# Macaron transformer block: NF4 gated feed-forward, causal rotary attention, feed-forward again

A Trainium2 kernel in raw Bass, and a series of changes to it. Each change is traced through the code, then its result is given.

The kernel runs a half-weighted gated feed-forward pass, causal attention with rotary embedding, and the feed-forward pass again, on explicit per-engine instruction streams. In the first pass Pool, ACT and DVE expand NF4 codes unit by unit, PE turns each unit in PSUM banks 4 and 5, and ACT and DVE split it into high and low parts in `wT[u]`, which `spill` and `reload` move through DRAM for later use. `gate_up` and `down` multiply those parts, and `silu`, `hidden`, `hs_hi` and `hs_lo` form the operands between them. Attention walks eight groups of four heads by a shared plan that Pool, ACT, DVE and PE follow, with side work rotating over PSUM banks 5 to 7. Counting semaphores order the engines against each other, several of them starting from a credit such as `CREDIT = 2`.

## The inputs

The reference program's inputs, by name, type and shape:

~~~text
L0_attn_hidden_states: float32 [1, 1024, 512]
L0_attn_qkv_w: float32 [512, 1536]
L0_attn_qkv_b: float32 [1536]
L0_attn_out_w: float32 [512, 512]
L0_attn_out_b: float32 [512]
L0_ffn_gate_q: int32 [1792, 512]
L0_ffn_gate_absmax: float32 [14336]
L0_ffn_up_q: int32 [1792, 512]
L0_ffn_up_absmax: float32 [14336]
L0_ffn_down_q: int32 [512, 1792]
L0_ffn_down_absmax: float32 [14336]
~~~

## The kernel

This version passes the check below. Parts that the changes do not touch are left out, as marked.

~~~python
from contextlib import ExitStack
import concourse.bass as bass
from concourse import mybir
from concourse.alu_op_type import AluOpType as ALU
ACT = mybir.ActivationFunctionType
AX = mybir.AxisListType
F32 = mybir.dt.float32
F32R = mybir.dt.float32r
BF16 = mybir.dt.bfloat16
I32 = mybir.dt.int32
P = 128
BANK = 512
HALF = 512
NF4_BLOCK = 64
HEADS = 32
EPS = 1e-5
MASKED = -66560.0 * 4
CREDIT = 2
NF4_LINES = {
    "n01": (0.30380716919898987, 1.1266502141952515),
    "n23": (0.1301555633544922, 0.12570475041866302),
    "n45": (0.09966795146465302, 0.014562468975782394),
# ... lines 23 to 28 left out
LINE_ORDER = ["p1011", "p1213", "n23", "n45", "p1415", "n01", "p89"]
LINE_SLOT = {name: n for n, name in enumerate(LINE_ORDER)}
LINES = len(LINE_ORDER)
MERGES = 6
def macaron_block(nc, x, qkv_w, qkv_b, out_w, out_b, gate_q, gate_absmax, up_q, up_absmax,
                  down_q, down_absmax, rope_cos, rope_sin, identity, out):
    S, E = x.shape[1], x.shape[2]
    M = gate_q.shape[0]
    ST = S // P
    HT = ST // 2
    KT = E // P
    MT = M // P
    DU = MT // 2
    UNITS = MT + DU
    CALL_UNITS = MT + 2 * DU
    D = E // HEADS
    GH = 4
    GROUPS = HEADS // GH
    GW = GH * D
    SLOT = 64
    KA = 3 * D
    KB = KA + 2
    with ExitStack() as top:
        def sem(name):
            return top.enter_context(nc.semaphore(name))
        def sb(ctx, name, shape, dt):
            return ctx.enter_context(nc.sbuf_tensor(name, shape, dt))
# ... lines 56 to 109 left out
        ps = top.enter_context(nc.psum_tensor("ps", [P, 8, BANK], F32))
        scratch = nc.dram_tensor("weights_split", (UNITS, P, 2, 1024), F32, kind="Internal").ap()
# ... lines 112 to 126 left out
        down_used = sem("down_used")
        gate_done = sem("gate_done")
        up_done = sem("up_done")
        silu_done = sem("silu_done")
        hid_done = sem("hid_done")
        hs_hi_ready = sem("hs_hi_ready")
        hs_ready = sem("hs_ready")
        x_updated = sem("x_updated")
        const_set = sem("const_set")
        maxima_set = sem("maxima_set")
        waits_passed = sem("waits_passed")
        norm_stats = sem("norm_stats")
        norm_moments = sem("norm_moments")
# ... lines 140 to 178 left out
        PV_STEPS = [(half, kt) for half in range(2) for kt in range((half + 1) * HT)]
        NPV = len(PV_STEPS)
        DIAG = [kt * P >= half * HALF for half, kt in PV_STEPS]
        NDIAG = sum(DIAG)
        def first_col(half, kt):
            return max(0, kt * P - half * HALF)
        MAX_TILES = []
# ... lines 186 to 191 left out
        NMAX = len(MAX_TILES)
        NMAX_LOW = len([tile for tile in MAX_TILES if tile[0] < HT])
        TURNS = [(operand, pair, half) for half in range(2) for operand in "kq" for pair in range(2)]
        TURNS += [("m", pair, half) for half in range(2) for pair in range(2)]
        SIDE_KINDS = ("turn", "max", "turn_ctx")
        SIDE_BANK, SIDE_BANKS, PV_BANK = 5, 3, 4
        TAIL, TAIL_STEPS = 8, 2
        SIDE_STEP = 3
        STEP_COLUMNS = 43
# ... lines 201 to 218 left out
        def group_plan(before, this, following):
            work = side_work() if following else [[]] * NPV
            plan = [("stack", 0, 1)] if following and not this else []
            for n in range(NPV):
                side = list(work[n])
                if this and n < TAIL_STEPS:
                    per = TAIL // TAIL_STEPS
                    side += [("max", k, 0) for k in range(NMAX - TAIL + n * per, NMAX - TAIL + (n + 1) * per)]
                    if n == TAIL_STEPS - 1:
                        side.append(("stack_max", 1, 0))
                if before and n == 1:
                    side.append(("turn_ctx", 1, -1))
                if this and n == HT + 2:
                    side.append(("turn_ctx", 0, 0))
# ... lines 233 to 253 left out
        def side_engine(kind, n):
            return "act" if kind == "turn" and n % 4 < 3 else "dve"
        def sides_of(plan):
            return [side_engine(kind, n) for kind, n, _ in plan if kind in SIDE_KINDS]
        LEAD_PLAN, FIRST_PLAN = group_plan(False, False, True), group_plan(False, True, True)
        BODY_PLAN, LAST_PLAN = group_plan(True, True, True), group_plan(True, True, False)
        END_PLAN = [("pv", NPV - 1, -1), ("take_ctx", 1, -1), ("turn_ctx", 1, -1)]
        def leading(g):
            return isinstance(g, int) and g < 0
        def wait_apart(eng, signal, count):
            eng.wait_ge(signal, count)
            eng.sem_inc(waits_passed, 1)
        def sides_before(g, engine=None):
            def of(plan):
                return len([e for e in sides_of(plan) if engine in (None, e)])
            if isinstance(g, int) and g <= 0:
                return of(LEAD_PLAN) * (g + 1)
            before = of(LEAD_PLAN) + of(FIRST_PLAN)
            if isinstance(g, int) and g == GROUPS:
                return before + of(BODY_PLAN) * (g - 2) + of(LAST_PLAN)
            return before + of(BODY_PLAN) * (g - 1)
# ... lines 275 to 285 left out
        FIRST_CONSTS, CONSTS = 3, 5
        def wait_unit_free(eng, call, n):
            if isinstance(n, int) and n >= MT + 2:
                eng.wait_ge(down_used, 2 * DU * call + n - MT - 1)
            elif isinstance(n, int) and n < 2 and call > 0:
                eng.wait_ge(down_used, 2 * DU * call + n - 1)
            else:
                eng.wait_ge(up_done, 2 * MT * call + 2 * n + 2)
        def reload_count(v):
            first = UNITS + (v - UNITS) % 2
            return (v - first) // 2 + 1
        def rope(eng, nat, biased, swapped, st, ready, steps):
            dst = nat[:, bass.ds(st, 1), :].rearrange("p a (h t d) -> p (a h) t d", t=2, d=D // 2)
            src = biased[:, :].rearrange("p (h t d) -> p h t d", t=2, d=D // 2)
            tmp = swapped[:, :].rearrange("p (h t d) -> p h t d", t=2, d=D // 2)
            cos, sin = (tab[:, bass.ds(st, 1), :].rearrange("p a (t d) -> p a t d", t=2)
                        .broadcast_to([P, HEADS, 2, D // 2]) for tab in (cos_t, sin_t))
            wait_apart(eng, *ready)
            eng.tensor_tensor(dst, src, cos, ALU.mult).then_inc(steps, 1)
            eng.tensor_tensor(tmp, src[:, :, ::-1, :], sin, ALU.mult).then_inc(steps, 1)
            wait_apart(eng, steps, 3 * st + 3)
            eng.tensor_tensor(dst, dst, tmp, ALU.add).then_inc(steps, 1)
        def take_turn(eng, n, u, bank):
            operand, pair, half = TURNS[n]
            dst = {"k": kT[u], "q": qT, "m": qTm[u]}[operand][:, pair, half * HALF:(half + 1) * HALF]
            if side_engine("turn", n) == "act":
                eng.activation(dst, ps[:, bank, :], ACT.Copy).then_inc(side_taken["act"], 1)
            else:
                eng.tensor_copy(dst, ps[:, bank, :]).then_inc(side_taken["dve"], 1)
        block = top.enter_context(nc.Block())
        @block.sync
        def _(sp):
# ... lines 318 to 328 left out
            def spill(s, u):
                sp.wait_ge(lo_ready, s + 2)
                sp.dma_start(scratch[bass.ds(s, 1)].rearrange("a p h n -> (a p) h n"), wT[u][:, :, :].bitcast(F32)
                             ).then_inc(spilled[u], 16)
            def reload(s, call, n, u):
                wait_unit_free(sp, call, n)
                sp.dma_start(wT[u][:, :, :].bitcast(F32), scratch[bass.ds(s, 1)].rearrange("a p h n -> (a p) h n")
                             ).then_inc(reloaded[u], 16)
# ... lines 337 to 388 left out
        def _(pool):
            def shift_codes(s, u, k):
                wait_apart(pool, codes_loaded[u], 32 * k)
                pool.tensor_scalar(t_code[:, u, :], codes[u][:, :], 1.0, -7.0, ALU.mult, ALU.add).then_inc(t_ready, 1)
# ... lines 393 to 401 left out
            def scale_gate_up(s):
                scale_unit(s, absmax_gu[:, :, bass.ds(s, 1), :].rearrange("p a t b -> p a (t b)"), (2, E // NF4_BLOCK))
            def scale_down(s):
                scale_unit(s, absmax_d[:, :, bass.ds(4 * (s - MT), 4)], (KT, 2 * P // NF4_BLOCK))
            def inverse_deviation(half, first):
                pool.wait_ge(norm_moments, first + ST // 2 * (half + 1))
                a, b = half * HT, (half + 1) * HT
                base = rstd_steps[0]
                def step(ins):
                    rstd_steps[0] += 1
                    ins.then_inc(rstd_step, 1)
                    pool.wait_ge(rstd_step, rstd_steps[0])
                ve, r, rr, c = (rstd_tmp[:, n, :] for n in range(4))
                step(pool.tensor_scalar(ve, moments[:, a:b, 1], 1.0, EPS, ALU.mult, ALU.add))
                step(pool.tensor_tensor(r, ve, minus_half[:, :], ALU.pow))
                step(pool.tensor_tensor(rr, r, r, ALU.mult))
                step(pool.tensor_tensor(c, rr, ve, ALU.mult))
                step(pool.tensor_scalar(rr, c, -0.5, 1.5, ALU.mult, ALU.add))
                pool.tensor_tensor(rstd[:, a:b], r, rr, ALU.mult).then_inc(rstd_ready, 1)
# ... lines 421 to 437 left out
                    shift_codes(2 * i + u + 2, u, i + 2)
            pool.wait_ge(consts_loaded, 16 * CONSTS)
            for s in range(MT - 2, UNITS):
                (scale_gate_up if s < MT else scale_down)(s)
                if s + 2 < UNITS:
                    shift_codes(s + 2, s % 2, (s + 2) // 2 + 1)
            for half in range(2):
                inverse_deviation(half, ST)
            pool.wait_ge(raw_split, KT)
            pool.memset(stack_k[:, :, :, KA:KB], 1.0).then_inc(pads_set, 1)
            pool.memset(stack_k[:, :, :, KB:SLOT], 0.0).then_inc(pads_set, 1)
            pool.memset(stack_q[:, :, :, KA:SLOT], 0.0).then_inc(pads_set, 1)
            pool.sem_inc(q_rope, 1)
            with pool.Fori(0, ST) as st:
                rope(pool, q_nat, q_biased, q_swapped, st, (qk_biased, 2 * st + 1), q_rope)
            pool.wait_ge(xn_ready, 2 * ST)
            pool.wait_ge(xs_used, ST + CREDIT)
            pool.wait_ge(k_rope, 3 * ST + 1)
            pool.wait_ge(q_rope, 3 * ST + 1)
            for n in range(2):
                pool.memset(v_ext[n][:, :, :, D:D + 1], 1.0).then_inc(pads_set, 1)
                pool.memset(v_ext[n][:, :, :, D + 1:32], 0.0).then_inc(pads_set, 1)
            def attend(plan, g, u):
                for kind, n, rel in plan:
                    if kind == "stack":
                        qg = q_nat[:, :, bass.ds((g + 1) * GW, GW)].rearrange("p t (j d) -> p t j d", j=GH)
                        wait_apart(pool, stack_hi, 2 * (g + 1) + 2)
                        pool.tensor_tensor(stack_q[:, :, :, D:2 * D], qg, stack_q[:, :, :, 0:D], ALU.subtract
                                           ).then_inc(q_stacked, 1)
                        pool.tensor_scalar(stack_q[:, :, :, 2 * D:3 * D], stack_q[:, :, :, 0:D], 1.0, 0.0, ALU.mult,
                                           ALU.add).then_inc(q_stacked, 1)
                    if kind == "pv" and plan is FIRST_PLAN and HT <= n + 1 < HT + KT:
                        c = n + 1 - HT
                        for st in (2 * c, 2 * c + 1):
                            pool.tensor_tensor(xres[:, st, :], xres[:, st, :], out_bias[:, :], ALU.add
                                               ).then_inc(bias_added, 1)
                        pool.wait_ge(wo_hi_ready, 1)
                        pool.tensor_tensor(wo[1][:, c, :], raw_wo[:, c, :], wo[0][:, c, :].bitcast(F32), ALU.subtract
                                           ).then_inc(wo_split, 1)
                    if kind == "score" and DIAG[n // 2]:
                        half, kt = PV_STEPS[n // 2]
                        c = first_col(half, kt)
                        tile = probs[n // 2 % 2][n % 2][:, :, c:c + P]
                        wait_apart(pool, exp_done, 2 * NPV * g + n + 1 + CREDIT)
                        pool.affine_select(out=tile, in_=tile, compare_op=ALU.is_ge, fill=0.0, base=0,
                                           pattern=[[0, 2], [1, P]], channel_multiplier=-1).then_inc(diag_masked, 1)
# ... lines 484 to 488 left out
        def _(act):
# ... lines 490 to 492 left out
            def lines_first(s, u):
                act.wait_ge(t_ready, s + 1)
                act.wait_ge(merged, MERGES * s + 1)
                line("p1011", s, u, t_code)
                act.wait_ge(merged, MERGES * s + 3)
                line("p1213", s, u, t_code)
                act.wait_ge(t_neg_ready, s + 1)
                line("n23", s, u, t_neg)
                act.wait_ge(merged, MERGES * s + 5)
                line("n45", s, u, t_neg)
            def lines_last(s, u):
                act.wait_ge(merged, MERGES * s + 6)
                line("p1415", s, u, t_code)
                act.wait_ge(summed, s + 1)
                line("n01", s, u, t_neg)
                line("p89", s, u, t_code)
            def split_hi(s, u, k):
                act.wait_ge(w_turned, s + 2)
                wait_unit_free(act, 0, s)
                act.wait_ge(spilled[u], 16 * k)
                act.activation(wT[u][:, 0, :].rearrange("p (a n) -> p a n", a=2), ps[:, 4:6, :], ACT.Copy
                               ).then_inc(hi_ready, 1)
            def silu(call, mt, half):
                n = 2 * MT * call + 2 * mt + half
                act.wait_ge(gate_done, n + 1)
                act.wait_ge(hid_done, n + 1)
                act.activation(silu_g[:, half, :], ps[:, 2 * half, :], ACT.Silu).then_inc(silu_done, 1)
            def hs_hi(call, n, u, half, p):
                if n >= MT + 2:
                    act.wait_ge(down_used, 2 * DU * call + n - MT - 1)
                act.activation(hs[u][:, 0, :, :], hid[:, bass.ds(2 * p, 2), half * HALF:(half + 1) * HALF], ACT.Copy
                               ).then_inc(hs_hi_ready, 1)
# ... lines 525 to 549 left out
                    silu(0, s - 1, 0)
                    lines_last(s + 2, u)
                    silu(0, s - 1, 1)
            for s in range(MT - 1, UNITS):
                u = s % 2
                split_hi(s, u, s // 2 + 1)
                if s + 2 < UNITS:
                    lines_first(s + 2, u)
                if s <= MT:
                    silu(0, s - 1, 0)
                if s + 2 < UNITS:
                    lines_last(s + 2, u)
                if s <= MT:
                    silu(0, s - 1, 1)
                if s == MT:
                    act.wait_ge(hid_done, 2 * MT + CREDIT)
                if s >= MT:
                    hs_hi(0, s, u, 0, s - MT)
            for p in range(DU):
                v = UNITS + p
                hs_hi(0, v, v % 2, 1, p)
                if p >= DU - KT:
                    c = p - (DU - KT)
                    act.wait_ge(raw_loaded[c], 16)
                    act.activation(wqkv[0][:, c, :], raw_w[:, c, :], ACT.Copy).then_inc(raw_hi, 1)
            with act.Fori(0, ST // 2) as i:
                for u in range(2):
                    st = 2 * i + u
                    act.wait_ge(xn_turned, ST + st + 1)
                    act.wait_ge(xs_used, st + 1)
                    act.activation(xs[0][:, u, :, :], ps[:, 6 + u, :].rearrange("p (k s) -> p k s", k=KT), ACT.Copy
                                   ).then_inc(xT_hi_ready, 1)
            act.preload_act_table(ACT.Exp)
            act.wait_ge(k_rope, 3 * ST + 1)
            act.wait_ge(q_rope, 3 * ST + 1)
            def attend(plan, g, u):
                side = 0
                for kind, n, rel in plan:
                    if kind == "stack":
                        if not leading(g):
                            act.wait_ge(side_ready, sides_before(g) + side)
                        cols = bass.ds((g + 1) * GW, GW)
                        for nat, stack in ((k_nat, stack_k), (q_nat, stack_q)):
                            act.activation(stack[:, :, :, 0:D].bitcast(F32R),
                                           nat[:, :, cols].rearrange("p t (j d) -> p t j d", j=GH), ACT.Copy
                                           ).then_inc(stack_hi, 1)
                    if kind == "stage_v" and plan is FIRST_PLAN:
                        act.wait_ge(wo_loaded, 16)
                        act.activation(wo[0][:, :, :], raw_wo[:, :, :], ACT.Copy).then_inc(wo_hi_ready, 1)
                    if kind == "score":
                        half, kt = PV_STEPS[n // 2]
                        c = first_col(half, kt)
                        act.wait_ge(scored, 2 * NPV * g + n + 1)
                        act.wait_ge(pv_done, NPV * g + n // 2 + 1)
                        act.activation(probs[n // 2 % 2][n % 2][:, :, c:HALF], ps[:, 2 * (n % 2):2 * (n % 2) + 2, c:HALF],
                                       ACT.Exp, scale=float(D) ** -0.5).then_inc(exp_done, 1)
                    if kind == "take_ctx":
                        act.wait_ge(pv_done, NPV * (g + rel) + CREDIT + (NPV if n else HT))
                        if not isinstance(g, int) or 2 * (g + rel) + n > 0:
                            act.wait_ge(inverted, 2 * (g + rel) + n)
                        act.activation(ctxT[:, :], ps[:, PV_BANK, :], ACT.Copy).then_inc(ctxT_taken, 1)
                    if kind in SIDE_KINDS:
                        if side_engine(kind, n) == "act":
                            act.wait_ge(side_ready, sides_before(g) + side + 1)
                            take_turn(nc.scalar, n, 1 - u if rel else u, SIDE_BANK + side % SIDE_BANKS)
                        side += 1
# ... lines 616 to 646 left out
        def _(dve):
# ... lines 648 to 654 left out
            def merge_first(s):
                dve.wait_ge(lines_ready, LINES * s + 2)
                dve.tensor_tensor(slot("p1213"), slot("p1011"), slot("p1213"), ALU.max).then_inc(merged, 1)
                dve.wait_ge(lines_ready, LINES * s + 4)
                dve.tensor_tensor(slot("n45"), slot("n23"), slot("n45"), ALU.min).then_inc(merged, 1)
            def merge_last(s, u):
                dve.wait_ge(lines_ready, LINES * s + 5)
                own(s, 1)
                dve.tensor_tensor(slot("p1415"), slot("p1213"), slot("p1415"), ALU.max).then_inc(merged, 1)
                dve.wait_ge(lines_ready, LINES * s + 6)
                own(s, 2)
                dve.tensor_tensor(slot("n45"), slot("n01"), slot("n45"), ALU.min).then_inc(merged, 1)
                own(s, 4)
                dve.scalar_tensor_tensor(slot("n01"), t_neg[:, u, :], NF4_SLOPE_67, slot("n45"), ALU.mult, ALU.min
                                         ).then_inc(merged, 1)
                dve.wait_ge(lines_ready, LINES * s + 7)
                own(s, 3)
                dve.scalar_tensor_tensor(slot("p89"), slot("p1415"), 0.0, slot("p89"), ALU.max, ALU.max
                                         ).then_inc(merged, 1)
            def split_lo(s, u):
                dve.wait_ge(hi_ready, s + 1)
                dve.tensor_tensor(wT[u][:, 1, :].rearrange("p (a n) -> p a n", a=2), ps[:, 4:6, :],
                                  wT[u][:, 0, :].rearrange("p (a n) -> p a n", a=2).bitcast(F32), ALU.subtract
                                  ).then_inc(lo_ready, 1)
            def hidden(call, mt, half):
                n = 2 * MT * call + 2 * mt + half
                dve.wait_ge(silu_done, n + 1)
                dve.wait_ge(up_done, n + 5)
                dve.tensor_tensor(hid[:, bass.ds(mt, 1), half * HALF:(half + 1) * HALF].rearrange("p a n -> p (a n)"),
                                  silu_g[:, half, :], ps[:, 2 * half + 1, :], ALU.mult).then_inc(hid_done, 1)
            def hs_lo(k, u, half, p):
                dve.wait_ge(hs_hi_ready, k)
                dve.tensor_tensor(hs[u][:, 1, :, :], hid[:, bass.ds(2 * p, 2), half * HALF:(half + 1) * HALF],
                                  hs[u][:, 0, :, :].bitcast(F32), ALU.subtract).then_inc(hs_ready, 1)
            def add_down(n, half):
                dve.wait_ge(down_used, DU * (n + 1))
                for t in reversed(range(HT)):
                    st = half * HT + t
                    dve.scalar_tensor_tensor(xres[:, st, :], ps[:, 4 * half + t, :], 0.5, xres[:, st, :],
                                             ALU.mult, ALU.add).then_inc(x_updated, 1)
# ... lines 695 to 702 left out
            def rstd_of(st):
                return rstd[:, bass.ds(st, 1)]
            def normalize(st):
                dve.tensor_scalar(xn[:, st % 2, :], xres[:, st, :], moments[:, st, 0:1], rstd[:, st:st + 1],
                                  ALU.subtract, ALU.mult).then_inc(xn_ready, 1)
            def norm_lo(n0, st):
                dve.wait_ge(xT_hi_ready, n0 + st + 1)
                dve.tensor_tensor(xT_lo[:, :, st * P:(st + 1) * P],
                                  ps[:, 6 + st % 2, :].rearrange("p (k s) -> p k s", k=KT),
                                  xT_hi[:, :, st * P:(st + 1) * P].bitcast(F32), ALU.subtract).then_inc(xT_ready, 1)
            def norm_tiles(n0, half):
                tiles = range(half * HT, (half + 1) * HT)
                normalize(tiles[0])
                for st in tiles:
                    if st + 1 in tiles:
                        normalize(st + 1)
                    norm_lo(n0, st)
# ... lines 720 to 758 left out
            for s in range(MT - 1, UNITS):
# ... lines 760 to 764 left out
                if s <= MT:
                    hidden(0, s - 1, 0)
                if s + 2 < UNITS:
                    merge_last(s + 2, u)
                if s <= MT:
                    hidden(0, s - 1, 1)
                if s >= MT:
                    hs_lo(s - MT + 1, u, 0, s - MT)
            for p in range(DU):
                v = UNITS + p
                hs_lo(DU + p + 1, v % 2, 1, p)
                if p == 0:
                    add_down(0, 0)
                if p == 1:
                    dve.wait_ge(x_updated, HT)
                    norm_statistics(ST, 0)
                if p >= DU - KT:
                    c = p - (DU - KT)
                    dve.wait_ge(raw_hi, c + 1)
                    dve.tensor_tensor(wqkv[1][:, c, :], raw_w[:, c, :], wqkv[0][:, c, :].bitcast(F32), ALU.subtract
                                      ).then_inc(raw_split, 1)
            def normalize_tile(st, u):
                dve.tensor_scalar(xn[:, u, :], xres[:, bass.ds(st, 1), :].rearrange("p a e -> p (a e)"),
                                  moments_of(st), rstd_of(st), ALU.subtract, ALU.mult).then_inc(xn_ready, 1)
            def tile_lo(st, u):
                dve.wait_ge(xT_hi_ready, ST + st + 1)
                dve.tensor_tensor(xs[1][:, u, :, :], ps[:, 6 + u, :].rearrange("p (k s) -> p k s", k=KT),
                                  xs[0][:, u, :, :].bitcast(F32), ALU.subtract).then_inc(xT_ready, 1)
            def take_qkv(st, u):
                dve.wait_ge(xs_used, st + 1 + CREDIT)
                dve.wait_ge(q_rope, 3 * st + 1)
                dve.tensor_tensor(q_biased[:, :], ps[:, 3 * u, :], qkv_bias[:, 0:E], ALU.add).then_inc(qk_biased, 1)
                dve.tensor_tensor(k_biased[:, :], ps[:, 3 * u + 1, :], qkv_bias[:, E:2 * E], ALU.add).then_inc(qk_biased, 1)
                dve.tensor_tensor(v_nat[:, bass.ds(st, 1), :].rearrange("p a e -> p (a e)"), ps[:, 3 * u + 2, :],
                                  qkv_bias[:, 2 * E:3 * E], ALU.add).then_inc(qkv_taken, 1)
                rope(dve, k_nat, k_biased, k_swapped, st, (qk_biased, 2 * st + 2), k_rope)
# ... lines 801 to 812 left out
                    normalize_tile(st + 2, u)
                    tile_lo(st + 1, 1 - u)
                    take_qkv(st, u)
            tile_lo(ST - 1, 1)
            take_qkv(ST - 2, 0)
            take_qkv(ST - 1, 1)
            dve.wait_ge(xs_used, ST + CREDIT)
            dve.wait_ge(pads_set, 7)
            dve.memset(maxima[:, :, :, :], -3.0e38).then_inc(maxima_set, 1)
            dve.wait_ge(maxima_set, 1)
            def attend(plan, g, u):
                side = 0
                for kind, n, rel in plan:
                    bank = SIDE_BANK + side % SIDE_BANKS
                    if kind == "stack":
                        kg = k_nat[:, :, bass.ds((g + 1) * GW, GW)].rearrange("p t (j d) -> p t j d", j=GH)
                        dve.wait_ge(stack_hi, 2 * (g + 1) + 1)
                        dve.tensor_copy(stack_k[:, :, :, D:2 * D], stack_k[:, :, :, 0:D]).then_inc(k_stacked, 1)
                        dve.tensor_tensor(stack_k[:, :, :, 2 * D:3 * D], kg, stack_k[:, :, :, 0:D], ALU.subtract
                                          ).then_inc(k_stacked, 1)
                    if kind == "stage_v":
                        if not leading(g):
                            dve.wait_ge(pv_done, NPV * g + CREDIT)
                        dve.tensor_copy(v_ext[1 - u][:, :, :, 0:D],
                                        v_nat[:, :, bass.ds((g + 1) * GW, GW)].rearrange("p t (j d) -> p t j d", j=GH)
                                        ).then_inc(v_staged, 1)
                    if kind == "turn" and side_engine(kind, n) == "dve":
                        dve.wait_ge(side_ready, sides_before(g) + side + 1)
                        take_turn(nc.vector, n, 1 - u if rel else u, bank)
                    if kind == "max":
                        st, c, width, heads = MAX_TILES[n]
                        dve.wait_ge(side_ready, sides_before(g) + side + 1)
                        dve.tensor_reduce(maxima[:, c // BANK, st, heads[0]:heads[-1] + 1:2],
                                          ps[:, bank, 0:len(heads) * width].rearrange("p (j n) -> p j n", n=width),
                                          AX.X, ALU.max).then_inc(side_taken["dve"], 1)
                    if kind == "stack_max":
                        tiles = slice(n * HT, (n + 1) * HT)
                        dve.wait_ge(side_taken["dve"], sides_before(g, "dve") + sides_of(plan)[:side].count("dve"))
                        dve.tensor_tensor(row_max[:, tiles, :], maxima[:, 0, tiles, :], maxima[:, 1, tiles, :], ALU.max
                                          ).then_inc(row_max_step, 1)
                        dve.wait_ge(row_max_step, 2 * (g + rel) + n + 1)
                        dve.tensor_scalar(stack_q[:, tiles, :, KA].bitcast(F32R), row_max[:, tiles, :], -1.0, None,
                                          ALU.mult).then_inc(max_stacked, 1)
                        dve.wait_ge(max_stacked, 4 * (g + rel) + 2 * n + 1)
                        dve.scalar_tensor_tensor(stack_q[:, tiles, :, KA + 1], row_max[:, tiles, :], -1.0,
                                                 stack_q[:, tiles, :, KA], ALU.mult, ALU.subtract
                                                 ).then_inc(max_stacked, 1)
                    if kind == "turn_ctx":
                        gc = g + rel
                        dve.wait_ge(side_ready, sides_before(g) + side + 1)
                        tile = ps[:, bank, :].rearrange("p (t j d) -> p t j d", t=HT, j=GH)
                        dve.reciprocal(inv_den[:, n, :, :], tile[:, :, :, D]).then_inc(inverted, 1)
                        dve.wait_ge(inverted, 2 * gc + n + 1)
                        dve.tensor_tensor(ctx_nat[:, n * HT:(n + 1) * HT, bass.ds(gc * GW, GW)]
                                          .rearrange("p t (j d) -> p t j d", j=GH), tile[:, :, :, 0:D],
                                          inv_den[:, n, :, :].unsqueeze(3).broadcast_to([P, HT, GH, D]), ALU.mult
                                          ).then_inc(side_taken["dve"], 1)
                    if kind in SIDE_KINDS:
                        side += 1
# ... lines 872 to 874 left out
            def ctx_low(st):
                u = st % 2
                dve.wait_ge(ctx_hi, st + 1)
                dve.tensor_tensor(xs[1][:, u, :, :], ps[:, 2 + u, :].rearrange("p (k s) -> p k s", k=KT),
                                  xs[0][:, u, :, :].bitcast(F32), ALU.subtract).then_inc(ctx_lo, 1)
            def add_attended(st):
                dve.wait_ge(projected, st + 1 + CREDIT)
                dve.tensor_tensor(xres[:, st, :], xres[:, st, :], ps[:, st % 2, :], ALU.add).then_inc(x_attended, 1)
                dve.wait_ge(x_attended, st + 1 + CREDIT)
                dve.bn_stats(stats[:, st, :], xres[:, st, :]).then_inc(norm_stats, 1)
                dve.wait_ge(norm_stats, 2 * ST + st + 1)
                dve.bn_aggr(moments[:, st, :], stats[:, st, :]).then_inc(norm_moments, 1)
            dve.wait_ge(bias_added, ST)
            ctx_low(0)
            for st in range(ST - 1):
                ctx_low(st + 1)
                add_attended(st)
                if st == HT + 1:
                    dve.wait_ge(rstd_ready, 5)
                    normalize(0)
                    normalize(1)
                if st == HT + 2:
                    norm_lo(2 * ST, 0)
                    normalize(2)
            norm_lo(2 * ST, 1)
            normalize(3)
            add_attended(ST - 1)
            norm_lo(2 * ST, 2)
            norm_lo(2 * ST, 3)
            dve.wait_ge(rstd_ready, 6)
            norm_tiles(2 * ST, 1)
            def hs_low(q, p):
                n = MT + DU * q + p
                hs_lo(DU * (2 + q) + p + 1, n % 2, 1 - q, p)
            with dve.Fori(0, MT - 1) as mt:
                for half in range(2):
                    hidden(1, mt, half)
            hs_low(0, 0)
            hs_low(0, 1)
            for half in range(2):
# ... lines 915 to 923 left out
        def _(pe):
            def turn(s, src):
                pe.wait_ge(w_ready, s + 1)
                pe.wait_ge(lo_ready, s + 1)
                for b in range(8):
                    ins = pe.transpose(ps[:, 4 + b // 4, (b % 4) * P:(b % 4 + 1) * P], src(b), ident[:, :])
                ins.then_inc(w_turned, 1)
            def turn_gate_up(s):
                turn(s, lambda b: w_scaled[:, b * P:(b + 1) * P])
            def turn_down(s):
                wv = w_scaled[:, :].rearrange("p (c m) -> p c m", c=KT)
                turn(s, lambda b: wv[:, b % 4, (b // 4) * P:(b // 4 + 1) * P])
            def weights_ready(v, u, k):
                if k is None:
                    pe.wait_ge(lo_ready, v + 2)
                else:
                    pe.wait_ge(reloaded[u], 16 * k)
            def gate_up(call, mt, v, u, k=None, halves=(0, 1)):
                weights_ready(v, u, k)
                for half in halves:
                    cols = slice(half * HALF, (half + 1) * HALF)
                    pe.wait_ge(hid_done, 2 * MT * call + 2 * mt + half + 1)
                    for g, done in ((0, gate_done), (1, up_done)):
                        bank = ps[:, 2 * half + g, :]
                        for kt in range(KT):
                            w = [wT[u][:, part, (4 * g + kt) * P:(4 * g + kt + 1) * P] for part in range(2)]
                            pe.matmul(bank, w[0], xT_hi[:, kt, cols], start=kt == 0, stop=False)
                            pe.matmul(bank, w[1], xT_hi[:, kt, cols], start=False, stop=False)
                            ins = pe.matmul(bank, w[0], xT_lo[:, kt, cols], start=False, stop=kt == KT - 1)
                        ins.then_inc(done, 1)
            def down(half, v, u, h, k, first, last):
                weights_ready(v, u, k)
                pe.wait_ge(hs_ready, h)
                for j in range(2):
                    for t in range(HT):
                        a = [hs[u][:, part, j, t * P:(t + 1) * P] for part in range(2)]
                        w = [wT[u][:, part, j * E:(j + 1) * E] for part in range(2)]
                        bank = ps[:, 4 * half + t, :]
                        pe.matmul(bank, a[0], w[0], start=first and j == 0, stop=False)
                        pe.matmul(bank, a[1], w[0], start=False, stop=False)
                        ins = pe.matmul(bank, a[0], w[1], start=False, stop=last and j == 1)
                ins.then_inc(down_used, 1)
            def norm_turn(n):
                pe.wait_ge(xn_ready, n + 1)
                if n >= 2:
                    pe.wait_ge(xT_ready, n - 1)
                for k in range(KT):
                    ins = pe.transpose(ps[:, 6 + n % 2, k * P:(k + 1) * P], xn[:, n % 2, k * P:(k + 1) * P], ident[:, :])
                ins.then_inc(xn_turned, 1)
            pe.sem_inc(w_turned, 1)
            pe.sem_inc(up_done, 4)
            pe.wait_ge(first_loaded, 16 * FIRST_CONSTS)
            for st in range(ST):
                norm_turn(st)
            turn_gate_up(0)
            pe.wait_ge(xT_ready, ST)
            gate_up(0, 0, 0, 0)
            turn_gate_up(1)
            gate_up(0, 1, 1, 1, halves=[0])
            turn_gate_up(2)
            gate_up(0, 1, 1, 1, halves=[1])
            with pe.Fori(0, MT // 2 - 2) as i:
                for w in range(2):
                    s, u = 2 * i + 3 + w, (1 + w) % 2
                    turn_gate_up(s)
                    gate_up(0, s - 1, s - 1, 1 - u)
            for s in range(MT - 1, UNITS):
                (turn_gate_up if s < MT else turn_down)(s)
                if s <= MT:
                    gate_up(0, s - 1, s - 1, (s - 1) % 2)
                else:
                    if s == MT + 1:
                        pe.wait_ge(hid_done, 2 * MT + CREDIT)
                    down(0, s - 1, (s - 1) % 2, s - MT, None, s == MT + 1, False)
            down(0, UNITS - 1, (UNITS - 1) % 2, DU, None, False, True)
            for p in range(DU):
                v = UNITS + p
                down(1, v, v % 2, DU + p + 1, reload_count(v), p == 0, p == DU - 1)
            pe.sem_inc(xs_used, CREDIT)
            pe.sem_inc(pv_done, CREDIT)
            def project(u, w, cols, banks, done):
                for b in range(cols // BANK):
                    c = slice(b * BANK, (b + 1) * BANK)
                    for kt in range(KT):
                        pe.matmul(ps[:, banks + b, :], xs[0][:, u, kt, :], w[0][:, kt, c], start=kt == 0, stop=False)
                        pe.matmul(ps[:, banks + b, :], xs[1][:, u, kt, :], w[0][:, kt, c], start=False, stop=False)
                        ins = pe.matmul(ps[:, banks + b, :], xs[0][:, u, kt, :], w[1][:, kt, c], start=False,
                                        stop=kt == KT - 1)
                ins.then_inc(done, 1)
            def turn_tile(st, u):
                pe.wait_ge(xn_ready, ST + st + 1)
                pe.wait_ge(xT_ready, ST + st - 1)
                for k in range(KT):
                    ins = pe.transpose(ps[:, 6 + u, k * P:(k + 1) * P], xn[:, u, k * P:(k + 1) * P], ident[:, :])
                ins.then_inc(xn_turned, 1)
            def project_qkv(st, u):
                pe.wait_ge(xT_ready, ST + st + 1)
# ... lines 1021 to 1035 left out
            def attend(plan, g, u):
# ... lines 1037 to 1054 left out
                for kind, n, rel in plan:
# ... lines 1056 to 1104 left out
                    if kind == "pv":
# ... lines 1106 to 1112 left out
                        if DIAG[n]:
                            pe.wait_ge(diag_masked, 2 * NDIAG * gc + 2 * sum(DIAG[:n + 1]))
                        pe.wait_ge(exp_done, 2 * NPV * gc + 2 * n + 2 + CREDIT)
                        for j in range(GH):
                            ins = pe.matmul(ps[32 * j:32 * (j + 1), PV_BANK, c:HALF], v_ext[uc][:, kt, j, :],
                                            probs[n % 2][j // 2][:, j % 2, c:HALF], start=kt == 0,
                                            stop=n in (HT - 1, NPV - 1), tile_position=(0, 32 * j))
                        ins.then_inc(pv_done, 1)
                    if kind == "turn_ctx":
                        pe.wait_ge(ctxT_taken, 2 * (g + rel) + n + 2)
                        wait_side_bank()
                        for t in range(HT):
                            ins = pe.transpose(ps[:, bank, t * P:(t + 1) * P], ctxT[:, t * P:(t + 1) * P], ident[:, :])
                        ins.then_inc(side_ready, 1)
                    if kind in SIDE_KINDS:
                        side += 1
            run_groups(pe, attend)
            def turn_ctx_tile(st, u):
                pe.wait_ge(ctx_lo, st + 1)
                for k in range(KT):
                    ins = pe.transpose(ps[:, 2 + u, k * P:(k + 1) * P], ctx_nat[:, st, k * P:(k + 1) * P], ident[:, :])
                ins.then_inc(ctx_turned, 1)
            pe.wait_ge(side_taken["dve"], sides_before(GROUPS, "dve") + 1)
            pe.wait_ge(wo_split, KT)
            def project_context(st, u):
                pe.wait_ge(ctx_lo, st + 1 + CREDIT)
                pe.wait_ge(x_attended, st + 1)
                project(u, wo, E, u, projected)
            pe.sem_inc(projected, CREDIT)
            turn_ctx_tile(0, 0)
# ... lines 1143 to 1145 left out
                project_context(st, st % 2)
                if st > HT:
                    norm_turn(2 * ST + st - HT - 1)
            norm_turn(2 * ST + HT - 1)
            pe.wait_ge(xT_ready, 2 * ST + HT)
            pe.wait_ge(x_attended, ST + CREDIT)
            gate_up(1, 0, 0, 0, reload_count(CALL_UNITS), halves=[0])
            for st in range(HT, ST):
                norm_turn(2 * ST + st)
            pe.wait_ge(xT_ready, 3 * ST)
            gate_up(1, 0, 0, 0, reload_count(CALL_UNITS), halves=[1])
            with pe.Fori(0, MT // 2 - 1) as i:
                for w in range(2):
                    mt, u = 2 * i + 1 + w, 1 - w
                    gate_up(1, mt, mt, u, i + reload_count(CALL_UNITS + 1 + w))
# ... lines 1161 to 1165 left out
_INPUTS = ["L0_attn_hidden_states", "L0_attn_qkv_w", "L0_attn_qkv_b", "L0_attn_out_w", "L0_attn_out_b",
# ... lines 1167 to 1179 left out
def kernel(**inputs):
# ... lines 1181 to 1188 left out
    for name, a in named:
        arrays[f"in_{name}"] = a
        args.append(nc.dram_tensor(f"in_{name}", a.shape, mybir.dt.from_np(a.dtype), kind="ExternalInput").ap())
    args.append(nc.dram_tensor("out_0", shape, F32, kind="ExternalOutput").ap())
# ... lines 1193 to 1196 left out
~~~

## The check

Each version is built for the chip and then run in the instruction-level simulator with its race detector on. The run must end, and the outputs must be finite and agree with the reference within bounds. A version can fail by a data race (a PSUM bank conflict among them), a semaphore race, a deadlock, NaN or inf, wrong values, a read of memory that it has not written, or a refusal by the build. The simulator fills memory that was never written with NaN and refuses most reads of bytes that still belong to an earlier tile.

## Change 1, to the kernel above

~~~diff
--- before.py
+++ after.py
@@ -130,6 +130,7 @@
         silu_done = sem("silu_done")
         hid_done = sem("hid_done")
         hs_hi_ready = sem("hs_hi_ready")
+        first_hs_ready = sem("first_hs_ready")
         hs_ready = sem("hs_ready")
         x_updated = sem("x_updated")
         const_set = sem("const_set")
@@ -222,8 +223,8 @@
             for n in range(NPV):
                 side = list(work[n])
                 if this and n < TAIL_STEPS:
-                    per = TAIL // TAIL_STEPS
-                    side += [("max", k, 0) for k in range(NMAX - TAIL + n * per, NMAX - TAIL + (n + 1) * per)]
+                    side += [("max", k, 0) for k in range(NMAX - TAIL + n * TAIL // TAIL_STEPS,
+                                                          NMAX - TAIL + (n + 1) * TAIL // TAIL_STEPS)]
                     if n == TAIL_STEPS - 1:
                         side.append(("stack_max", 1, 0))
                 if before and n == 1:
@@ -305,6 +306,10 @@
             eng.tensor_tensor(tmp, src[:, :, ::-1, :], sin, ALU.mult).then_inc(steps, 1)
             wait_apart(eng, steps, 3 * st + 3)
             eng.tensor_tensor(dst, dst, tmp, ALU.add).then_inc(steps, 1)
+        def hs_lo(eng, k, u, half, p, ready):
+            eng.wait_ge(hs_hi_ready, k)
+            eng.tensor_tensor(hs[u][:, 1, :, :], hid[:, 2 * p:2 * p + 2, half * HALF:(half + 1) * HALF],
+                              hs[u][:, 0, :, :].bitcast(F32), ALU.subtract).then_inc(ready, 1)
         def take_turn(eng, n, u, bank):
             operand, pair, half = TURNS[n]
             dst = {"k": kT[u], "q": qT, "m": qTm[u]}[operand][:, pair, half * HALF:(half + 1) * HALF]
@@ -441,6 +446,9 @@
                 (scale_gate_up if s < MT else scale_down)(s)
                 if s + 2 < UNITS:
                     shift_codes(s + 2, s % 2, (s + 2) // 2 + 1)
+                if s > MT:
+                    hs_lo(pool, s - MT, (s - 1) % 2, 0, s - MT - 1, first_hs_ready)
+            hs_lo(pool, DU, (UNITS - 1) % 2, 0, DU - 1, first_hs_ready)
             for half in range(2):
                 inverse_deviation(half, ST)
             pool.wait_ge(raw_split, KT)
@@ -553,6 +561,9 @@
             for s in range(MT - 1, UNITS):
                 u = s % 2
                 split_hi(s, u, s // 2 + 1)
+                if s >= MT:
+                    act.wait_ge(hid_done, 4 * (s - MT + 1) + CREDIT)
+                    hs_hi(0, s, u, 0, s - MT)
                 if s + 2 < UNITS:
                     lines_first(s + 2, u)
                 if s <= MT:
@@ -561,10 +572,6 @@
                     lines_last(s + 2, u)
                 if s <= MT:
                     silu(0, s - 1, 1)
-                if s == MT:
-                    act.wait_ge(hid_done, 2 * MT + CREDIT)
-                if s >= MT:
-                    hs_hi(0, s, u, 0, s - MT)
             for p in range(DU):
                 v = UNITS + p
                 hs_hi(0, v, v % 2, 1, p)
@@ -580,8 +587,6 @@
                     act.activation(xs[0][:, u, :, :], ps[:, 6 + u, :].rearrange("p (k s) -> p k s", k=KT), ACT.Copy
                                    ).then_inc(xT_hi_ready, 1)
             act.preload_act_table(ACT.Exp)
-            act.wait_ge(k_rope, 3 * ST + 1)
-            act.wait_ge(q_rope, 3 * ST + 1)
             def attend(plan, g, u):
                 side = 0
                 for kind, n, rel in plan:
@@ -589,7 +594,9 @@
                         if not leading(g):
                             act.wait_ge(side_ready, sides_before(g) + side)
                         cols = bass.ds((g + 1) * GW, GW)
-                        for nat, stack in ((k_nat, stack_k), (q_nat, stack_q)):
+                        for nat, stack, steps in ((k_nat, stack_k, k_rope), (q_nat, stack_q, q_rope)):
+                            if leading(g):
+                                act.wait_ge(steps, 3 * ST + 1)
                             act.activation(stack[:, :, :, 0:D].bitcast(F32R),
                                            nat[:, :, cols].rearrange("p t (j d) -> p t j d", j=GH), ACT.Copy
                                            ).then_inc(stack_hi, 1)
@@ -682,10 +689,6 @@
                 dve.wait_ge(up_done, n + 5)
                 dve.tensor_tensor(hid[:, bass.ds(mt, 1), half * HALF:(half + 1) * HALF].rearrange("p a n -> p (a n)"),
                                   silu_g[:, half, :], ps[:, 2 * half + 1, :], ALU.mult).then_inc(hid_done, 1)
-            def hs_lo(k, u, half, p):
-                dve.wait_ge(hs_hi_ready, k)
-                dve.tensor_tensor(hs[u][:, 1, :, :], hid[:, bass.ds(2 * p, 2), half * HALF:(half + 1) * HALF],
-                                  hs[u][:, 0, :, :].bitcast(F32), ALU.subtract).then_inc(hs_ready, 1)
             def add_down(n, half):
                 dve.wait_ge(down_used, DU * (n + 1))
                 for t in reversed(range(HT)):
@@ -768,11 +771,9 @@
                     merge_last(s + 2, u)
                 if s <= MT:
                     hidden(0, s - 1, 1)
-                if s >= MT:
-                    hs_lo(s - MT + 1, u, 0, s - MT)
             for p in range(DU):
                 v = UNITS + p
-                hs_lo(DU + p + 1, v % 2, 1, p)
+                hs_lo(dve, DU + p + 1, v % 2, 1, p, hs_ready)
                 if p == 0:
                     add_down(0, 0)
                 if p == 1:
@@ -905,7 +906,7 @@
             norm_tiles(2 * ST, 1)
             def hs_low(q, p):
                 n = MT + DU * q + p
-                hs_lo(DU * (2 + q) + p + 1, n % 2, 1 - q, p)
+                hs_lo(dve, DU * (2 + q) + p + 1, n % 2, 1 - q, p, hs_ready)
             with dve.Fori(0, MT - 1) as mt:
                 for half in range(2):
                     hidden(1, mt, half)
@@ -953,7 +954,10 @@
                         ins.then_inc(done, 1)
             def down(half, v, u, h, k, first, last):
                 weights_ready(v, u, k)
-                pe.wait_ge(hs_ready, h)
+                if h <= DU:
+                    pe.wait_ge(first_hs_ready, h)
+                else:
+                    pe.wait_ge(hs_ready, h - DU)
                 for j in range(2):
                     for t in range(HT):
                         a = [hs[u][:, part, j, t * P:(t + 1) * P] for part in range(2)]
~~~

The change moves the low-part subtraction of `hs` for the first `down` pass from DVE to Pool under a new semaphore `first_hs_ready`, issues ACT's `hs_hi` earlier, and moves the rope waits to the leading stack copies. Two things are to be checked: whether `hid_done` at `4 * (s - MT + 1) + CREDIT` covers the `hid` rows read, and whether `first_hs_ready` and `hs_ready` reach every count `down` awaits.

`hidden(0, mt, half)` raises `hid_done` once per call, call n = 2*mt + half, above a credit of 2: PE's `2 * MT + CREDIT` stands for all 2*MT calls. For unit s, with p = s - MT, `hs_hi` reads half 0 of rows 2p and 2p+1. The later of these is call 4p+2, and the wait asks for 4p+4 finished calls, so both rows are written. At s = MT it needs tiles 0 and 1 only; ACT issues the last `silu` at s = MT, before every later wait, so each can be met. The last wait, at s = UNITS-1, asks for `2 * MT + CREDIT`, so the `hs_hi` calls of half 1 after the loop stay covered without the removed wait. Pool reads the same rows after `hs_hi_ready` reaches p+1.

Pool signals `first_hs_ready` at s = MT+1 to UNITS-1 and once after the loop: DU increments for h = 1 to DU. In Pool's iteration s `scale_down(s)` precedes the `hs_lo` of unit s-1, and PE takes `turn_down(s)` before `down(0, s - 1, ...)`, the same order.

DVE's `hs_ready` loses exactly DU signals, and `h - DU` subtracts them. Each leading stack copy still waits for its own rope at `3 * ST + 1`.

Verdict: it passes the check.

Result: the version passed the check.

## Change 2, on top of change 1

~~~diff
--- before.py
+++ after.py
@@ -817,6 +817,9 @@
             tile_lo(ST - 1, 1)
             take_qkv(ST - 2, 0)
             take_qkv(ST - 1, 1)
+            dve.wait_ge(raw_hi, KT + 1)
+            dve.tensor_tensor(wo[1][:, :, :], raw_w[:, :, 0:E], wo[0][:, :, :].bitcast(F32), ALU.subtract
+                              ).then_inc(raw_split, 1)
             dve.wait_ge(xs_used, ST + CREDIT)
             dve.wait_ge(pads_set, 7)
             dve.memset(maxima[:, :, :, :], -3.0e38).then_inc(maxima_set, 1)
@@ -939,19 +942,19 @@
                     pe.wait_ge(lo_ready, v + 2)
                 else:
                     pe.wait_ge(reloaded[u], 16 * k)
-            def gate_up(call, mt, v, u, k=None, halves=(0, 1)):
+            def gate_up(call, mt, v, u, k=None, halves=(0, 1), parts=(0, 1)):
                 weights_ready(v, u, k)
                 for half in halves:
                     cols = slice(half * HALF, (half + 1) * HALF)
                     pe.wait_ge(hid_done, 2 * MT * call + 2 * mt + half + 1)
-                    for g, done in ((0, gate_done), (1, up_done)):
+                    for g in parts:
                         bank = ps[:, 2 * half + g, :]
                         for kt in range(KT):
                             w = [wT[u][:, part, (4 * g + kt) * P:(4 * g + kt + 1) * P] for part in range(2)]
                             pe.matmul(bank, w[0], xT_hi[:, kt, cols], start=kt == 0, stop=False)
                             pe.matmul(bank, w[1], xT_hi[:, kt, cols], start=False, stop=False)
                             ins = pe.matmul(bank, w[0], xT_lo[:, kt, cols], start=False, stop=kt == KT - 1)
-                        ins.then_inc(done, 1)
+                        ins.then_inc((gate_done, up_done)[g], 1)
             def down(half, v, u, h, k, first, last):
                 weights_ready(v, u, k)
                 if h <= DU:
@@ -1153,9 +1156,10 @@
             norm_turn(2 * ST + HT - 1)
             pe.wait_ge(xT_ready, 2 * ST + HT)
             pe.wait_ge(x_attended, ST + CREDIT)
-            gate_up(1, 0, 0, 0, reload_count(CALL_UNITS), halves=[0])
-            for st in range(HT, ST):
-                norm_turn(2 * ST + st)
+            for g in range(2):
+                gate_up(1, 0, 0, 0, reload_count(CALL_UNITS), halves=[0], parts=[g])
+                for st in (HT + 2 * g, HT + 2 * g + 1):
+                    norm_turn(2 * ST + st)
             pe.wait_ge(xT_ready, 3 * ST)
             gate_up(1, 0, 0, 0, reload_count(CALL_UNITS), halves=[1])
             with pe.Fori(0, MT // 2 - 1) as i:
~~~

The change adds a DVE subtraction into `wo[1]` before attention and splits the second call's first `gate_up` half into its gate and up parts, with two `norm_turn` calls after each. Two things are to be checked: whether `norm_turn` finds `xn` filled and its `ps` bank free at each new place, and whether `raw_hi` reaches `KT + 1`, the count awaited before the subtraction.

With HT = 4 and ST = 8 the moved calls are `norm_turn(20)` to `norm_turn(23)`. Call n waits for `xn_ready` at n+1 and `xT_ready` at n-1. `norm_tiles(2 * ST, 1)` issues `normalize` 4 and 5 before its first `norm_lo`; tiles 6 and 7 follow the `norm_lo` of 4 and 5 respectively, which of the moved calls need turns 20 and 21 alone. The `xT_ready` count frees bank 6 or 7, and the gate and up parts write banks 0 and 1. This place holds.

`raw_hi` rises with ACT's copy into `wqkv[0][:, c, :]`, for c = 0 to KT-1: four times, since KT = 4. DVE's paired subtractions await counts 1 to 4. The new wait asks for 5, after ACT has spent its four copies.

DVE stops there, ahead of its `attend`. Its `stack` step gives no `k_stacked`, so the key stack stays incomplete, ACT's first `take_turn` finds no `side_ready`, and PE's wait on `side_taken["dve"]` cannot be met. The subtraction also reads `wo[0]` before ACT fills it in `FIRST_PLAN`, but the wait blocks first.

Verdict: it deadlocks.

Result: the version deadlocked.

~~~text
DeadlockException: Deadlock detected!
simulate(): machine quiescent with 38 timeline(s) still parked — deadlock:
  core 0 I-1232: parked on SemWait { wait: SyncWait { sync_type: semaphore, id: 159, ant_name: Some("side_ready"), wait_mode: sem_ge_imm, wait_value: Some(1), wait_reg: None }, receive_overhead_ns: 8 }
  core 0 I-1234: parked on DeviceAcquire { device: Engine { engine: Activation, component: WAIT_STAGE }, role: OTHER, parts: DeviceParts { mask: 65535, mode: 0 } }
  core 0 I-1236: parked on DeviceAcquire { device: Engine { engine: Activation, component: WAIT_STAGE }, role: OTHER, parts: DeviceParts { mask: 65535, mode: 0 } }
  core 0 I-1238: parked on DeviceAcquire { device: Engine { engine: Activation, component: WAIT_STAGE }, role: OTHER, parts: DeviceParts { mask: 65535, mode: 0 } }
[cut]
~~~

## Change 3, to the kernel above

~~~diff
--- before.py
+++ after.py
@@ -580,8 +580,7 @@
                     act.activation(xs[0][:, u, :, :], ps[:, 6 + u, :].rearrange("p (k s) -> p k s", k=KT), ACT.Copy
                                    ).then_inc(xT_hi_ready, 1)
             act.preload_act_table(ACT.Exp)
-            act.wait_ge(k_rope, 3 * ST + 1)
-            act.wait_ge(q_rope, 3 * ST + 1)
+            act.wait_ge(pads_set, 3)
             def attend(plan, g, u):
                 side = 0
                 for kind, n, rel in plan:
@@ -979,22 +978,20 @@
             pe.wait_ge(xT_ready, ST)
             gate_up(0, 0, 0, 0)
             turn_gate_up(1)
-            gate_up(0, 1, 1, 1, halves=[0])
-            turn_gate_up(2)
-            gate_up(0, 1, 1, 1, halves=[1])
-            with pe.Fori(0, MT // 2 - 2) as i:
+            with pe.Fori(0, MT // 2 - 1) as i:
                 for w in range(2):
-                    s, u = 2 * i + 3 + w, (1 + w) % 2
-                    turn_gate_up(s)
-                    gate_up(0, s - 1, s - 1, 1 - u)
-            for s in range(MT - 1, UNITS):
-                (turn_gate_up if s < MT else turn_down)(s)
-                if s <= MT:
-                    gate_up(0, s - 1, s - 1, (s - 1) % 2)
-                else:
-                    if s == MT + 1:
-                        pe.wait_ge(hid_done, 2 * MT + CREDIT)
-                    down(0, s - 1, (s - 1) % 2, s - MT, None, s == MT + 1, False)
+                    s, u = 2 * i + 1 + w, (1 + w) % 2
+                    gate_up(0, s, s, u, halves=[0])
+                    turn_gate_up(s + 1)
+                    gate_up(0, s, s, u, halves=[1])
+            gate_up(0, MT - 1, MT - 1, (MT - 1) % 2, halves=[0])
+            turn_down(MT)
+            gate_up(0, MT - 1, MT - 1, (MT - 1) % 2, halves=[1])
+            for s in range(MT + 1, UNITS):
+                turn_down(s)
+                if s == MT + 1:
+                    pe.wait_ge(hid_done, 2 * MT + CREDIT)
+                down(0, s - 1, (s - 1) % 2, s - MT, None, s == MT + 1, False)
             down(0, UNITS - 1, (UNITS - 1) % 2, DU, None, False, True)
             for p in range(DU):
                 v = UNITS + p
~~~

The change replaces ACT's waits on `k_rope` and `q_rope` before attention with a wait on `pads_set`, and places the turns of units 2 to `MT` between the two halves of the preceding `gate_up`. Two things are to be checked: whether PE's waits on `lo_ready` and `hid_done` can be met in the new order, and whether `k_nat` and `q_nat` are fully rotated before ACT copies them into `stack_k` and `stack_q`.

`gate_up(0, s, s, u, halves=[0])` waits for `lo_ready` at s+2, the count `turn_gate_up(s + 1)` also awaits. Its halves wait for `hid_done` at 2s+1 and 2s+2; above the credit of 2 these are the two `hidden` calls of unit s-1, whose matmuls PE has already issued. PE's order holds.

`rope` fills `k_nat` tile by tile, with three `k_rope` increments each. `pads_set` at 3 counts Pool's three pad memsets, queued ahead of Pool's rope loop. ACT's last copy before attention, st = 7, needs `normalize_tile(7, ...)`, which DVE issues after `take_qkv(4, ...)` has awaited `q_rope` at 13. Pool has therefore roped four tiles, and the memsets before them are done.

ACT goes from that copy through the satisfied wait to the lead `stack`, reading `nat[:, :, cols]`, all eight tiles, `k_nat` first. Tile 7 of `k_nat` needs `tile_lo(ST - 1, 1)`, which waits for ACT's copy, then the projection, then `take_qkv(ST - 1, 1)`. The read takes bytes not yet written as `k_nat`; `q_nat` has the same fault next.

Verdict: it reads memory that it has not written, or goes out of bounds.

Result: the version read memory that it had not written, or went out of bounds.

~~~text
RuntimeError: Attempt to read data for sbuf tensor k_nat (id: 64) accessed memory that's potentially conflicting with
  - hid (line 55, 
~~~

## Change 4, to the kernel above

~~~diff
--- before.py
+++ after.py
@@ -979,22 +979,20 @@
             pe.wait_ge(xT_ready, ST)
             gate_up(0, 0, 0, 0)
             turn_gate_up(1)
-            gate_up(0, 1, 1, 1, halves=[0])
-            turn_gate_up(2)
-            gate_up(0, 1, 1, 1, halves=[1])
-            with pe.Fori(0, MT // 2 - 2) as i:
+            with pe.Fori(0, MT // 2 - 1) as i:
                 for w in range(2):
-                    s, u = 2 * i + 3 + w, (1 + w) % 2
-                    turn_gate_up(s)
-                    gate_up(0, s - 1, s - 1, 1 - u)
-            for s in range(MT - 1, UNITS):
-                (turn_gate_up if s < MT else turn_down)(s)
-                if s <= MT:
-                    gate_up(0, s - 1, s - 1, (s - 1) % 2)
-                else:
-                    if s == MT + 1:
-                        pe.wait_ge(hid_done, 2 * MT + CREDIT)
-                    down(0, s - 1, (s - 1) % 2, s - MT, None, s == MT + 1, False)
+                    s, u = 2 * i + 1 + w, (1 + w) % 2
+                    gate_up(0, s, s, u, halves=[0])
+                    turn_gate_up(s + 1)
+                    gate_up(0, s, s, u, halves=[1])
+            gate_up(0, MT - 1, MT - 1, (MT - 1) % 2, halves=[0])
+            turn_down(MT)
+            gate_up(0, MT - 1, MT - 1, (MT - 1) % 2, halves=[1])
+            for s in range(MT + 1, UNITS):
+                turn_down(s)
+                if s == MT + 1:
+                    pe.wait_ge(hid_done, 2 * MT + CREDIT)
+                down(0, s - 1, (s - 1) % 2, s - MT, None, s == MT + 1, False)
             down(0, UNITS - 1, (UNITS - 1) % 2, DU, None, False, True)
             for p in range(DU):
                 v = UNITS + p
~~~

The change reorders PE's first-call loop so that, from unit 1 on, each `gate_up` runs its first half, then the next unit's turn, then its second half. Two things are to be checked: whether the waits on `lo_ready`, `hid_done` and `up_done` across PE, ACT and DVE can all be met in this order, and whether loop and tail process every unit once with the matching `wT[u]`.

`gate_up(0, s, ...)` waits for `lo_ready` at s+2 in half 0, and `turn_gate_up(s + 1)` waits for the same count, so banks 4 and 5 are free for that turn. Half h waits for `hid_done` at 2s+h+1; above the credit of 2 this is `hidden(0, s - 1, h)`. It needs unit s-1's products, already issued, and its `silu` stands in ACT's iteration s, where `split_hi` awaits turn s, not turn s+1. `split_hi(s, ...)` waits for `up_done` at 2s+2, which above the credit of 4 is 2s-2 halves, units 0 to s-2. PE issues these before turn s. Hence `wT[u]` is not overwritten before half 1 of its unit, and at s = MT+1 the count covers all 2*MT halves, issued before `turn_down(MT + 1)`.

The loop's s = 2i+1+w runs from 1 to MT-2 and turns units 2 to MT-1. Its `u = (1 + w) % 2` equals s % 2, the slot that `split_hi` fills. Unit 0 precedes it and unit MT-1 follows, around `turn_down(MT)`; the tail turns MT+1 to UNITS-1 and runs each `down` of the preceding unit once.

Verdict: it passes the check.

Result: the version passed the check.

## Change 5, to the kernel above

~~~diff
--- before.py
+++ after.py
@@ -977,14 +977,9 @@
                 norm_turn(st)
             turn_gate_up(0)
             pe.wait_ge(xT_ready, ST)
-            gate_up(0, 0, 0, 0)
-            turn_gate_up(1)
-            gate_up(0, 1, 1, 1, halves=[0])
-            turn_gate_up(2)
-            gate_up(0, 1, 1, 1, halves=[1])
-            with pe.Fori(0, MT // 2 - 2) as i:
+            with pe.Fori(0, MT // 2 - 1) as i:
                 for w in range(2):
-                    s, u = 2 * i + 3 + w, (1 + w) % 2
+                    s, u = 2 * i + 1 + w, (1 + w) % 2
                     turn_gate_up(s)
                     gate_up(0, s - 1, s - 1, 1 - u)
             for s in range(MT - 1, UNITS):
@@ -1133,7 +1128,7 @@
                     ins = pe.transpose(ps[:, 2 + u, k * P:(k + 1) * P], ctx_nat[:, st, k * P:(k + 1) * P], ident[:, :])
                 ins.then_inc(ctx_turned, 1)
             pe.wait_ge(side_taken["dve"], sides_before(GROUPS, "dve") + 1)
-            pe.wait_ge(wo_split, KT)
+            pe.wait_ge(raw_split, KT + 1)
             def project_context(st, u):
                 pe.wait_ge(ctx_lo, st + 1 + CREDIT)
                 pe.wait_ge(x_attended, st + 1)
~~~

The change folds PE's unrolled opening `gate_up` calls into the `Fori` loop, so that each unit is turned before the previous unit's `gate_up`, and replaces the wait on `wo_split` before the output projection with one on `raw_split`. Two things are to be checked: whether `raw_split` reaches `KT + 1` only once `wo[1]` is complete, and whether `lo_ready` and `up_done` still advance in the loop's order.

`raw_split` is raised by DVE's subtraction into `wqkv[1][:, c, :]`, for c = 0 to KT-1. KT is 4, and Pool's `pool.wait_ge(raw_split, KT)` awaits those four. `wo[1]` is written elsewhere: by Pool in `FIRST_PLAN`, under `.then_inc(wo_split, 1)`. So `raw_split` says nothing of `wo[1]`, and PE's new wait asks for 5 where the subtractions give 4.

The loop's s runs from 1 to MT-2, turning s and then multiplying unit s-1 in slot `1 - u`; the tail continues at MT-1. `turn_gate_up(s)` awaits `lo_ready` at s+1, as `gate_up` of unit s-1 does. `split_hi` of unit s awaits `up_done` at 2s+2, units 0 to s-2 above the credit of 4, issued before turn s. This place holds.

PE stops ahead of `turn_ctx_tile(0, 0)` and `pe.sem_inc(projected, CREDIT)`. Without that turn `ctx_turned` stays still, the high copy behind `ctx_hi` has no input, and DVE waits in `ctx_low(0)` for `ctx_hi` at 1. DVE, the source of `raw_split`, thus waits on PE while PE waits on it, and `projected` stays below the 3 that `add_attended(0)` needs.

Verdict: it deadlocks.

Result: the version deadlocked.

~~~text
DeadlockException: Deadlock detected!
simulate(): machine quiescent with 29 timeline(s) still parked — deadlock:
  core 0 I-181: parked on SemWait { wait: SyncWait { sync_type: semaphore, id: 172, ant_name: Some("projected"), wait_mode: sem_ge_imm, wait_value: Some(3), wait_reg: None }, receive_overhead_ns: 0 }
  core 0 I-1859: parked on SemWait { wait: SyncWait { sync_type: semaphore, id: 169, ant_name: Some("ctx_turned"), wait_mode: sem_ge_reg, wait_value: None, wait_reg: Some("Activation_tmp_1856") }, receive_overhead_ns: 4 }
  core 0 I-3324: parked on SemWait { wait: SyncWait { sync_type: semaphore, id: 170, ant_name: Some("ctx_hi"), wait_mode: sem_ge_imm, wait_value: Some(1), wait_reg: None }, receive_overhead_ns: 7 }
[cut]
~~~
